# A change to a kernel

A Trainium2 kernel in raw Bass. Each change is traced through the code before it is run; then its result is given, and at the end why.

## The inputs

The reference program's inputs, by name, type and shape:

~~~text
x: float32 [8, 256, 288]
cond_1152: float32 [8, 288]
L0_cond_qkv_w: float32 [288, 864]
L0_cond_qkv_b: float32 [864]
L0_cond_proj_w: float32 [288, 288]
L0_cond_proj_b: float32 [288]
L0_cond_fc1_w: float32 [288, 1152]
L0_cond_fc1_b: float32 [1152]
L0_cond_fc2_w: float32 [1152, 288]
L0_cond_fc2_b: float32 [288]
L0_cond_ada_w: float32 [288, 1728]
L0_cond_ada_b: float32 [1728]
L1_cond_g1: float32 [1]
L1_cond_g2: float32 [1]
L1_cond_qkv_w: float32 [864, 288]
L1_cond_qkv_b: float32 [864]
L1_cond_qg: float32 [1]
L1_cond_kg: float32 [1]
L1_cond_proj_w: float32 [288, 288]
L1_cond_proj_b: float32 [288]
L1_cond_fc1_w: float32 [1152, 288]
L1_cond_fc1_b: float32 [1152]
L1_cond_fc2_w: float32 [288, 1152]
L1_cond_fc2_b: float32 [288]
L1_cond_ada_w: float32 [1728, 288]
L1_cond_ada_b: float32 [1728]
~~~

## The kernel

This version passes the check below. Parts that the changes do not touch are left out, as marked.

~~~python
from contextlib import ExitStack
import numpy as np
import concourse.bass as bass
from concourse import mybir
F32 = mybir.dt.float32
F32R = mybir.dt.float32r
U32 = mybir.dt.uint32
I32 = mybir.dt.int32
ALU = mybir.AluOpType
ACT = mybir.ActivationFunctionType
AX = mybir.AxisListType
P = 128
NB = 8
FREE = 2
TOK = 256
NT = TOK // P
D = 288
H = 16
DH = D // H
F = 4 * D
NM = F // P
# ... lines 22 to 24 left out
BLK = BH * DH
TAILH = H - 2 * BH
TAIL = BLK - TAILH * DH
KSUM = 96
GH = 4
# ... lines 30 to 35 stand in the diff
BIG = 2.0 ** 100
ADA_KIND = 2 * P + 3 * REM
# ... lines 38 to 41 left out
BANK_MAX, BANK_ST, BANK_AV, BANK_A, BANK_C = (0, 1), (2, 3), 4, (5, 6), 7
BANK_F1, BANK_F2 = (0, 1, 2), (3, 4)
def wait(eng, sem, value):
    if isinstance(value, int) and value <= 0:
        return
    eng.wait_ge(sem, value)
def held(eng, value):
    return value if isinstance(value, int) else eng.to_reg(value)
class Batch:
    def __init__(self, layer, pair, offset):
        self.pair, self.par = pair + offset // 2, offset % 2
        self.first = isinstance(self.pair, int) and self.pair == 0 and self.par == 0
# ... lines 54 to 57 left out
        self.layer = layer
# ... lines 59 to 69 left out
def groups_at(layer, st, s, after):
    got = []
    for g in range(NG):
        at = PROB_V[layer] + GROUP_PACE[layer] * g + after
        if at == s and st.has_c:
            got.append((st.c, g))
# ... lines 76 to 97 stand in the diff
    def __init__(self, layer, k, i):
        self.n, self.a, self.b, self.c, self.t = (Batch(layer, k, i + o) for o in (3, 2, 1, 0, -1))
        self.has_n, self.has_a, self.has_b = i + 3 <= 7, 0 <= i + 2 <= 7, 0 <= i + 1 <= 7
        self.has_c, self.has_t = 0 <= i <= 7, i >= 1
def token_group(u, half, c):
    return 16 * half + GH * u + c
def build(nc, A, out):
    with ExitStack() as ctx:
        sb = lambda name, shape, dt=F32: ctx.enter_context(nc.sbuf_tensor(name, shape, dt))
        sem = lambda name: ctx.enter_context(nc.semaphore(name))
# ... lines 108 to 119 left out
        wproj = sb("wproj", [P, 2, NG, D], F32R)
# ... lines 121 to 131 left out
        big = sb("big", [P, 2, 2, H * TOK], F32R)
        stack = big[:, :, :, :].rearrange("p a b (h t) -> p a b h t", h=H)
        flat = big[:, :, :, :].rearrange("p a b c -> p (a b c)")
        w1 = flat[:, 0:5 * F].rearrange("p (k n) -> p k n", k=5)
# ... lines 136 to 142 stand in the diff
            rs = sa("rs", [P, NT, 2 * H])
            rt = sa("rt", [P, NT, 2 * H])
            qk_y = sa("qk_y", [P, 3, 2, TOK])
            qk_hi = sa("qk_hi", [P, 3, 2, TOK], F32R)
            qk_lo = sa("qk_lo", [P, 3, 2, TOK], F32R)
            v_sb = sa("v_sb", [P, 2, NT, H, 32])
            mx = sa("mx", [P, NT, H])
# ... lines 150 to 155 stand in the diff
            o_y = sa("o_y", [P, 2, TOK])
            o_hi = sa("o_hi", [P, 2, NG, TOK], F32R)
# ... lines 158 to 171 stand in the diff
            apart = sd("apart", [TG, 2, TOK])
            apart_r = sd("apart_r", [TG, 2, TOK], F32R)
            c_e = sd("c_e", [P, 3, NB])
            c_t = sd("c_t", [P, 3, NB])
        by_group = lambda rows, par, side, g: big[0:rows, par, side, g::NGT]
# ... lines 177 to 179 left out
        ps = ctx.enter_context(nc.psum_tensor("ps", [P, 8, 512], F32))
        gates_dram = nc.dram_tensor("gates_scratch", (2, NB, 2, D), F32, kind="Internal").ap()
        x_first, x_rest, const_in, ada_in = sem("x_first"), sem("x_rest"), sem("const_in"), sem("ada_in")
        ada_w_in, gain_set = sem("ada_w_in"), sem("gain_set")
# ... lines 184 to 190 stand in the diff
        bn_done, stats_done, var_done, rstd_done = sem("bn_done"), sem("stats_done"), sem("var_done"), sem("rstd_done")
        z_done, zt_ps, y_done = sem("z_done"), sem("zt_ps"), sem("y_done")
        hs_hi, hs_rem, hs_lo = sem("hs_hi"), sem("hs_rem"), sem("hs_lo")
        qk_ps, row_done, v_ps, v_done = sem("qk_ps"), sem("row_done"), sem("v_ps"), sem("v_done")
        vrow_out, v_in, mask_in = sem("vrow_out"), [sem("v_in0"), sem("v_in1")], sem("mask_in")
        apart_rounded = sem("apart_rounded")
        sq_done, ss_done, rs_chain, norm_done = sem("sq_done"), sem("ss_done"), sem("rs_chain"), sem("norm_done")
        qkt_ps, qky_done, qkhi_done, qklo_done = sem("qkt_ps"), sem("qky_done"), sem("qkhi_done"), sem("qklo_done")
        stack_in = [sem("stack_in0"), sem("stack_in1")]
        max_ps, max_done, maxt_ps, negmax_done = sem("max_ps"), sem("max_done"), sem("maxt_ps"), sem("negmax_done")
        maxrow_in = [sem("maxrow_in0"), sem("maxrow_in1")]
        st_ps, exp_done, av_ps, o_done = sem("st_ps"), sem("exp_done"), sem("av_ps"), sem("o_done")
        sum_ps, ln_done, recip_done = sem("sum_ps"), sem("ln_done"), sem("recip_done")
        oy_done, ohi_done, olo_done = sem("oy_done"), sem("ohi_done"), sem("olo_done")
        proj_ps, res_done, x_att = sem("proj_ps"), sem("res_done"), sem("x_att")
        gate_in = [sem("gate_in0"), sem("gate_in1")]
        f1_ps, gelu_done, ghi_done, glo_done = sem("f1_ps"), sem("gelu_done"), sem("ghi_done"), sem("glo_done")
        f2_ps, f2b_done, f2g_done, x_mlp = sem("f2_ps"), sem("f2b_done"), sem("f2g_done"), sem("x_mlp")
        out_done = sem("out_done")
# ... lines 210 to 229 left out
        def stack_count(B, back):
            use = B.pair + 4 * B.layer + (1 if B.par or not back else 0)
            return use * (STACK_DMAS * 16)
# ... lines 233 to 238 left out
        def _(sp):
            x_view = A["x"].rearrange("(k a) (t p) d -> p k a t d", a=2, p=P)
            out_view = out.rearrange("(k a) (t p) d -> p k a t d", a=2, p=P)
            gates_view = gates_dram.rearrange("l (k a) g d -> l k a g d", a=2)
# ... lines 243 to 250 stand in the diff
                        wait(sp, f2g_done, NT * (NB * B.layer - 1 + B.b) if B.layer else 0)
                    else:
                        wait(sp, res_done, (B.n - 1) * NT)
                elif isinstance(B.b, int) and B.b < 2:
                    sp.wait_ge(res_done, NT * (NB * (B.layer + 1) - 1 + B.b))
# ... lines 256 to 260 left out
            def stack_rows(B, side, free):
                made = held(sp, B.n * 3 + (side + 1))
                if side == 0:
                    wait(sp, st_ps, free)
                sp.wait_ge(qkhi_done, made)
                hi = qk_hi[0:BLK, side, :, :].rearrange("p a t -> p (a t)").bitcast(F32)
                lo = qk_lo[0:BLK, side, :, :].rearrange("p a t -> p (a t)").bitcast(F32)
                for r, part in zip((0, 1, 2) if side == 0 else (0, 2, 1), (hi, hi, lo)):
# ... lines 269 to 271 left out
                    sp.dma_start(to.bitcast(F32), part).then_inc(stack_in[B.par], 16)
            def stack_tail(B, free):
                made = held(sp, B.n * 3 + 3)
                wait(sp, st_ps, free)
                sp.wait_ge(qkhi_done, made)
                hi = qk_hi[TAIL:BLK, 2, :, :].bitcast(F32)
                lo = qk_lo[TAIL:BLK, 2, :, :].bitcast(F32)
                to = lambda r, side: stack[DH * r:DH * r + DH, B.par, side, 2 * BH:H, :].bitcast(F32)
                sp.dma_start(to(0, 0), hi[:, 0, :]).then_inc(stack_in[B.par], 16)
                sp.dma_start(to(0, 1), hi[:, 1, :]).then_inc(stack_in[B.par], 16)
                sp.dma_start(to(1, 0), hi[:, 0, :]).then_inc(stack_in[B.par], 16)
                sp.dma_start(to(2, 1), hi[:, 1, :]).then_inc(stack_in[B.par], 16)
                sp.wait_ge(qklo_done, made)
                sp.dma_start(to(2, 0), lo[:, 0, :]).then_inc(stack_in[B.par], 16)
                sp.dma_start(to(1, 1), lo[:, 1, :]).then_inc(stack_in[B.par], 16)
            def max_row(B, half):
                sp.wait_ge(negmax_done, B.n * 2 + (half + 1))
                sp.dma_start(stack[KSUM:KSUM + 1, B.par, 0, 8 * half:8 * half + 8, :].bitcast(F32),
                             negmax[:, half, :].bitcast(F32)).then_inc(maxrow_in[half], 16)
            def v_to_dram(B):
                sp.wait_ge(v_done, (B.n + 1) * NT)
                sp.dma_start(v_dram[B.par].rearrange("(t p) d -> p t d", t=NT), v_rows[:, :, :]
                             ).then_inc(vrow_out, 16)
            def v_to_groups(B):
                sp.wait_ge(vrow_out, (B.n + 1) * 16)
                wait(sp, av_ps, B.n * NG - NG if isinstance(B.n, int) else B.n * NG + (-NG))
                sp.dma_start(v_group[:, B.par, :, 0:DH],
                             v_dram[B.par].rearrange("(j g) (h d) -> h j g d", j=TG, h=H)).then_inc(v_in[B.par], 16)
            def max_row_tok(B):
                sp.wait_ge(negmax_done, B.n * 2 + 2)
                for half in range(2):
                    sp.dma_start(stack[KSUM:KSUM + 1, B.par, 0, 8 * half:8 * half + 8, :].bitcast(F32),
                                 negmax_tok[64 * half:64 * half + 64, :].bitcast(F32)).then_inc(maxrow_in[half], 16)
            def attention(layer):
                def step(k, i):
                    st = Stages(layer, k, i)
                    if layer == 1 and st.has_c:
                        max_row(st.c, 1)
                    if st.has_c:
                        load_gate(st.c, 0)
                    if layer == 1 and st.has_b:
# ... lines 313 to 319 stand in the diff
                    if layer == 0 and st.has_b:
                        max_row_tok(st.b)
                    if st.has_a:
                        stack_tail(st.a, st.c.n * H + H if st.has_c else 0)
# ... lines 324 to 336 stand in the diff
            sp.dma_start(ada_b[:, :, :], A["ada_b"]).then_inc(const_in, 16)
            sp.dma_start(ident[:, :], A["ident"]).then_inc(const_in, 16)
            sp.dma_start(sumsel[:, :], A["sumsel"]).then_inc(const_in, 16)
            sp.dma_start(mask_x[:, :], A["mask_x"]).then_inc(const_in, 16)
            sp.dma_start(mask_w[:, :], A["mask_w"]).then_inc(const_in, 16)
            sp.dma_start(gains[:, :], A["gains"]).then_inc(const_in, 16)
            sp.dma_start(apart[:, :, :], A["apart"]).then_inc(const_in, 16)
            load_weights(0, 0)
            sp.wait_ge(zeroed, 4)
            sp.wait_ge(apart_rounded, 1)
            for par in range(2):
                for side in range(2):
                    sp.dma_start(stack[MROW:MROW + TG, par, side, :, :].bitcast(F32),
                                 apart_r[:, side, :].bitcast(F32).unsqueeze(1).to_broadcast([TG, H, TOK])
# ... lines 351 to 354 left out
            sp.dma_start(ada_w[:, :, :], A["ada_w1"]).then_inc(ada_w_in, 16)
            for layer in range(2):
                sp.wait_ge(ada_rowed, 4 * layer + 4)
                if layer == 1:
                    sp.wait_ge(tanh_done, 1)
                sp.dma_start(gates_dram[layer].rearrange("b g d -> b (g d)"),
# ... lines 361 to 374 stand in the diff
            sp.wait_ge(out_done, 16 * (NB // 2))
        @block.gpsimd
        def _(pool):
# ... lines 378 to 417 left out
            def o_low(B, g):
                pool.wait_ge(ohi_done, B.n * NG + (g + 1))
                pool.tensor_tensor(o_lo[:, B.par, g, :], o_y[:, g % 2, :], o_hi[:, B.par, g, :].bitcast(F32),
                                   ALU.subtract).then_inc(olo_done, 1)
            def add_attention(B, t):
                pool.wait_ge(res_done, B.n * NT + (t + 1))
                xt = x_sb[:, B.pair, B.par, t, :]
                pool.tensor_tensor(xt, xt, res[:, t, :], ALU.add).then_inc(x_att, 1)
            def attention(layer):
                def step(k, i):
                    st = Stages(layer, k, i)
                    for s in range(SLOTS):
                        for g in groups_at(layer, st, s, DIVIDE):
                            o_low(*g)
                        if st.has_n and s == NORM[layer] + 1:
                            norm_scale(st.n, 0)
                        if st.has_n and s == SPLIT_H[layer]:
                            h_lo(st.n, 0)
                        if st.has_t and s - 2 in PROJECT[layer]:
                            add_attention(st.t, PROJECT[layer].index(s - 2))
                        if st.has_a and layer == 1 and s in (7, 8):
# ... lines 439 to 445 stand in the diff
                pool.tensor_tensor(g_lo[:, B.par, 3 * j:3 * j + 3, :], g_y[:, par, :, :],
                                   g_hi[:, B.par, 3 * j:3 * j + 3, :].bitcast(F32), ALU.subtract).then_inc(glo_done, 1)
            def add_mlp(B, t):
                pool.wait_ge(f2g_done, B.n * NT + (t + 1))
# ... lines 450 to 455 stand in the diff
                        norm_scale(d, 1)
                    if 0 <= i + 1 <= 7:
                        g_low(e, 0)
                    if i + 2 <= 7:
                        h_lo(d, 1)
                    if 0 <= i:
                        add_mlp(f, 0)
                    if 0 <= i + 1 <= 7:
                        g_low(e, 1)
# ... lines 465 to 497 stand in the diff
                wait(act, hs_lo, q)
                for blk in range(3):
                    rows = P if blk < 2 else 3 * REM
                    act.wait_ge(zt_ps, q * 2 + (1 if blk < 2 else 2))
                    src = ps[0:rows, BANK_A[0], blk * TOK:(blk + 1) * TOK] if blk < 2 else ps[0:rows, BANK_A[1], 0:TOK]
                    act.activation(y[0:rows, blk, :], src, ACT.Identity,
                                   bias=mod[0:rows, B.layer, 2 * phase, blk, B.pair, B.par:B.par + 1],
                                   scale=mod[0:rows, B.layer, 2 * phase + 1, blk, B.pair, B.par:B.par + 1]
                                   ).then_inc(y_done, 1)
            def qk_out(B, t, side):
                act.wait_ge(qk_ps, B.n * 4 + (2 * t + side + 1))
                if t == 0 and side == 0:
                    wait(act, qkt_ps, B.n * 3)
                bank = BANK_A[side]
                act.activation(qk_row[:, t, side * D:(side + 1) * D], ps[:, bank, 0:D], ACT.Copy
# ... lines 513 to 518 left out
            def heads_out(B, unit):
                act.wait_ge(qkt_ps, B.n * 3 + (unit + 1))
                wait(act, qklo_done, B.n * 3 - 2 + unit if isinstance(B.n, int) else B.n * 3 + (unit - 2))
                rows, bank = BLK, BANK_A[unit % 2]
                if unit < 2:
                    act.activation(qk_y[0:rows, unit, :, :].rearrange("p a t -> p (a t)"), ps[0:rows, bank, :],
                                   ACT.Copy, scale=qk_gain[0:rows, B.layer, unit:unit + 1]).then_inc(qky_done, 1)
# ... lines 526 to 530 left out
            def v_out(B, t):
                act.wait_ge(v_ps, B.n * NT + (t + 1))
                act.wait_ge(av_ps, B.n * NG + (-NG))
                act.activation(v_sb[:, B.par, t, :, 0:DH],
                               ps[:, BANK_A[t], 0:D].rearrange("p (h d) -> p h d", h=H), ACT.Copy).then_inc(v_done, 1)
# ... lines 536 to 540 left out
            def negate_max_tok(B):
                act.wait_ge(max_done, B.n * H + H)
                for half in range(2):
                    wait(act, maxrow_in[half], B.n * 16)
                act.activation(negmax_tok[:, :], mx_tok[:, :], ACT.Copy, scale=-1.0).then_inc(negmax_done, 2)
            def exps_tok(B, e):
                act.wait_ge(st_ps, B.n * H + 2 * e + 2)
                wait(act, av_ps, B.n * NG + (e // 2 - 1))
# ... lines 549 to 551 left out
            def exps(B, h):
                act.wait_ge(st_ps, B.n * H + (h + 1))
                g = h // GH
                wait(act, av_ps, B.n * NG + (g - 1))
                act.activation(prob[:, h % (2 * GH), :, :].rearrange("p a t -> p (a t)"),
                               ps[:, BANK_ST[h % 2], :], ACT.Exp).then_inc(exp_done, 1)
            def o_copy(B, g):
                act.wait_ge(av_ps, B.n * NG + (g + 1))
                wait(act, oy_done, B.n * NG + (g - 1))
                act.activation(o_sb[:, g % 2, :], ps[:, BANK_AV, 0:TOK], ACT.Copy).then_inc(o_done, 1)
            def reciprocals(B, g):
                act.wait_ge(sum_ps, B.n * NG + (g + 1))
                wait(act, recip_done, B.n * NG + g)
                act.activation(lnsum[:, :], ps[:, BANK_C, 0:TOK], ACT.Ln).then_inc(ln_done, 1)
                act.wait_ge(ln_done, B.n * NG + (g + 1))
                wait(act, oy_done, B.n * NG + (g - 1))
                act.activation(recip[:, g % 2, :], lnsum[:, :], ACT.Exp, scale=-1.0).then_inc(recip_done, 1)
            def attention(layer):
                def step(k, i):
                    st = Stages(layer, k, i)
                    if not (i > 1 and isinstance(k, int)) and i != 2:
                        act.preload_act_table_set(LN_SET)
                    for s in range(SLOTS):
                        if st.has_c and layer == 0 and s < 8:
                            exps_tok(st.c, s)
                        if st.has_c and layer == 1:
                            exps(st.c, s)
                        for g in groups_at(layer, st, s, O_COPY):
                            o_copy(*g)
                        for g in groups_at(layer, st, s, RECIP):
                            reciprocals(*g)
                        if st.has_n and s == Z_T[layer] + 1:
                            modulate(st.n, 0)
                        if st.has_a and s - 1 in QK[layer]:
                            t = QK[layer].index(s - 1)
                            qk_out(st.a, t, 0)
                            qk_out(st.a, t, 1)
                        if st.has_a and layer == 1 and s - 2 in QK[layer]:
                            squares(st.a, QK[layer].index(s - 2))
                        if st.has_a and HEADS_T[layer] + 1 <= s < HEADS_T[layer] + 4:
                            heads_out(st.a, s - HEADS_T[layer] - 1)
                        if st.has_b and layer == 1 and s == V[layer] + 1:
                            v_out(st.b, 0)
                            v_out(st.b, 1)
                        if st.has_b and layer == 0 and s == MAX_TOK + 8:
                            negate_max_tok(st.b)
                        if layer == 1 and st.has_c and s == 4:
# ... lines 599 to 605 stand in the diff
                if m % 3 == 0:
                    wait(act, glo_done, B.n * 3 + (j - 1))
                func = ACT.Gelu if B.layer == 0 else ACT.Gelu_apprx_tanh
# ... lines 609 to 629 stand in the diff
            act.wait_ge(ada_rowed, 8)
            gates = ada_row[:, 4 * ADA_KIND:ADA]
            act.activation(gates, gates, ACT.Tanh).then_inc(tanh_done, 1)
# ... lines 633 to 641 stand in the diff
            def split_lo(layer, phase):
# ... lines 643 to 649 stand in the diff
                        dve.scalar_tensor_tensor(out=hi, in0=hi.bitcast(F32), scalar=mask_w[:, 0:1], in1=raw,
                                                 op0=ALU.mult, op1=ALU.add).then_inc(w_lo, 1)
            def stats(B, phase):
                q = q_of(B, phase)
                if phase == 1:
                    dve.wait_ge(x_att, (B.n + 1) * NT + FREE)
# ... lines 656 to 678 left out
                        ins.then_inc(z_done, 1)
# ... lines 680 to 685 stand in the diff
                dve.wait_ge(hs_hi, q + 1)
                rem = hs[:, B.par, 2, :]
                dve.scalar_tensor_tensor(out=rem, in0=rem.bitcast(F32), scalar=mask_x[:, 0:1], in1=y[:, 2, :],
                                         op0=ALU.mult, op1=ALU.add).then_inc(hs_rem, 1)
            def v_out(B, t):
                dve.wait_ge(v_ps, B.n * NT + (t + 1))
                wait(dve, vrow_out, B.n * 16)
                dve.tensor_copy(v_rows[:, t, :], ps[:, BANK_A[t], 0:D]).then_inc(v_done, 1)
            def head_sums(B, t):
# ... lines 695 to 698 left out
                for side in range(2):
                    dve.tensor_reduce(ss[:, t, side * H:side * H + 2 * BH].rearrange("p (b h) -> p b h", b=2),
# ... lines 701 to 727 left out
            def qk_high(B, unit):
                rows = BLK
                dve.wait_ge(qky_done, B.n * 3 + (unit + 1))
                if unit == 0:
                    first = isinstance(B.n, int) and B.n == 0
                    if not first:
                        other = 1 - B.par
                        dve.wait_ge(stack_in[other], stack_count(B, -1))
                dve.tensor_copy(qk_hi[0:rows, unit, :, :], qk_y[0:rows, unit, :, :]).then_inc(qkhi_done, 1)
            def head_max(B, h):
                dve.wait_ge(max_ps, B.n * H + (h + 1))
# ... lines 739 to 742 left out
            def group_max(B, e):
                dve.wait_ge(max_ps, B.n * H + 2 * e + 2)
# ... lines 745 to 749 left out
            def divide(B, g):
                G = B.n * NG
                dve.wait_ge(recip_done, G + (g + 1))
                wait(dve, olo_done, G + (g - 1))
                dve.tensor_tensor(o_y[:, g % 2, :], o_sb[:, g % 2, :], recip[:, g % 2, :], ALU.mult).then_inc(oy_done, 1)
                dve.wait_ge(oy_done, G + (g + 1))
                if g == 0:
                    wait(dve, proj_ps, B.n * NT - NT if isinstance(B.n, int) else B.n * NT + (-NT))
                dve.tensor_copy(o_hi[:, B.par, g, :], o_y[:, g % 2, :]).then_inc(ohi_done, 1)
            def gated(B, t):
# ... lines 760 to 764 left out
                dve.wait_ge(x_att, B.n * NT + (t + 1 - NT + FREE))
                dve.tensor_tensor(res[:, t, :], ps[:, BANK_C, 0:D], gate[:, B.par, :], ALU.mult).then_inc(res_done, 1)
            def attention(layer):
                def step(k, i):
                    st = Stages(layer, k, i)
                    for s in range(SLOTS):
                        if st.has_n and s == NORM[layer]:
                            if layer == 0 and i == -1:
                                dve.wait_ge(x_rest, 16 * (NB // 2 - 1))
                            stats(st.n, 0)
                        if st.has_n and s == NORM[layer] + 2:
                            normalize(st.n, 0)
                        for g in groups_at(layer, st, s, DIVIDE):
                            divide(*g)
                        if st.has_n and s == SPLIT_H[layer]:
                            h_hi(st.n, 0)
                        if st.has_t and s - 1 in PROJECT[layer]:
                            gated(st.t, PROJECT[layer].index(s - 1))
                        if st.has_b and layer == 0 and s == V[layer] + 1:
                            v_out(st.b, 0)
                            v_out(st.b, 1)
                        if st.has_a and layer == 1 and s - 3 in QK[layer]:
                            head_sums(st.a, QK[layer].index(s - 3))
                        if st.has_a and layer == 1 and s == 6:
                            rsqrt_heads(st.a, [(st.b, h) for h in max_heads(6) + max_heads(7)] if st.has_b else [])
                        if st.has_a and HEADS_T[layer] + 2 <= s < HEADS_T[layer] + 5:
                            qk_high(st.a, s - HEADS_T[layer] - 2)
                        if st.has_b and layer == 0 and MAX_TOK <= s < MAX_TOK + 8:
                            group_max(st.b, s - MAX_TOK)
# ... lines 794 to 800 stand in the diff
                    wait(dve, f2_ps, B.n * NT - NT if isinstance(B.n, int) else B.n * NT + (-NT))
                par = (B.par + j) % 2
                dve.tensor_copy(g_hi[:, B.par, 3 * j:3 * j + 3, :], g_y[:, par, :, :]).then_inc(ghi_done, 1)
            def bias_gate(B, t):
# ... lines 805 to 807 left out
                if t == 0:
                    dve.wait_ge(b2_in, 16 * (B.layer + 1))
                    dve.wait_ge(x_att, NT * NB * (B.layer + 1) + FREE)
                wait(dve, x_mlp, B.n * NT - NT + t + 1 if isinstance(B.n, int) else B.n * NT + (t + 1 - NT))
                dve.tensor_tensor(res[:, t, :], ps[:, BANK_F2[t], 0:D], b2[:, :], ALU.add).then_inc(f2b_done, 1)
# ... lines 813 to 828 stand in the diff
                    if 0 <= i:
                        bias_gate(f, 0)
                    if 0 <= i + 1 <= 7:
# ... lines 832 to 838 stand in the diff
            dve.wait_ge(const_in, 16 * 7)
# ... lines 840 to 848 left out
            split_lo(0, 0)
            for layer in range(2):
# ... lines 851 to 859 left out
                for kind in range(4):
                    for blk in range(3):
# ... lines 862 to 864 left out
                        src = ps[0:rows, 4 * layer, at:at + NB]
                        if kind % 2 == 0:
                            ins = dve.tensor_copy(o, src)
                        elif layer == 0:
                            ins = dve.tensor_scalar(o, src, 1.0, None, ALU.add)
                        else:
                            ins = dve.tensor_scalar(o, src, 1.0, gains[0:rows, kind // 2:kind // 2 + 1], ALU.add, ALU.mult)
                ins.then_inc(mod_set, 1)
# ... lines 873 to 885 stand in the diff
            def transpose_z(B, phase):
# ... lines 887 to 892 stand in the diff
                                           z[:, t, blk * P:(blk + 1) * P], ident[:, :])
# ... lines 894 to 913 left out
            def v_product(B, t):
                rows_product(BANK_A[t], B, t, wqkv, slice(2 * D, 3 * D)).then_inc(v_ps, 1)
# ... lines 916 to 935 left out
            def max_scores(B, h):
                if h == 0:
                    pe.wait_ge(stack_in[B.par], stack_count(B, 0))
                wait(pe, max_done, B.n * H + (h - 1))
# ... lines 940 to 944 left out
            def max_scores_tok(B, e):
                if e == 0:
                    pe.wait_ge(stack_in[B.par], stack_count(B, 0))
                wait(pe, max_done, B.n * H + 2 * e - 2)
# ... lines 949 to 953 left out
            def scores_tok(B, e):
# ... lines 955 to 957 left out
                wait(pe, exp_done, B.n * H + 2 * e - 2)
# ... lines 959 to 962 left out
                ins.then_inc(st_ps, 2)
            def prob_v_tok(B, u):
                pe.wait_ge(exp_done, B.n * H + GH * (u + 1))
                wait(pe, o_done, B.n * NG + u)
# ... lines 967 to 975 left out
                ins.then_inc(av_ps, 1)
            def transpose_max(B, half):
                pe.wait_ge(max_done, B.n * H + 8 * (half + 1))
# ... lines 979 to 982 left out
            def scores(B, h):
                if h % 8 == 0:
                    pe.wait_ge(maxrow_in[h // 8], B.n * 16 + 16)
                wait(pe, exp_done, B.n * H + (h - 1))
# ... lines 987 to 1005 left out
            def project(B, t):
                if t == 0:
                    pe.wait_ge(ohi_done, (B.n + 1) * NG)
                    pe.wait_ge(olo_done, (B.n + 1) * NG)
# ... lines 1010 to 1016 left out
            def attention(layer):
                def step(k, i):
                    st = Stages(layer, k, i)
                    a, b, c, t_ = st.a, st.b, st.c, st.t
                    def free_a(stage):
# ... lines 1022 to 1035 left out
                        elif layer == 1:
                            if st.has_b:
                                pe.wait_ge(v_done, b.n * NT + NT)
                            elif st.has_n:
                                pe.wait_ge(y_done, (st.n.qa + 1) * 3)
                    def free_c(stage, part):
                        if layer == 0:
                            if stage == "project":
                                pe.wait_ge(*((ln_done, (t_.n + 1) * NG) if part == 0 else (res_done, t_.n * NT + 1)))
                            elif part == 0:
                                if st.has_t:
                                    pe.wait_ge(res_done, (t_.n + 1) * NT)
                            else:
                                pe.wait_ge(ln_done, c.n * NG + part)
                        elif stage == "project":
                            if st.has_c:
                                pe.wait_ge(ln_done, c.n * NG + part + 1)
                            else:
                                pe.wait_ge(*((ln_done, (t_.n + 1) * NG) if part == 0 else (res_done, t_.n * NT + 1)))
                        elif part == 0:
                            wait(pe, ln_done, c.n * NG)
                        elif part == 3:
                            pe.wait_ge(ln_done, t_.n * NG + 3)
                        elif st.has_t:
                            pe.wait_ge(res_done, t_.n * NT + part)
                        else:
                            pe.wait_ge(ln_done, c.n * NG + part)
                    for s in range(SLOTS):
# ... lines 1064 to 1100 left out
                        if layer == 1 and st.has_c and s == 3:
                            wait(pe, o_done, c.n * NG)
                            transpose_max(c, 1)
                        if layer == 1 and st.has_b and s == 11:
# ... lines 1105 to 1111 stand in the diff
                    pe.wait_ge(hs_lo, B.qm + 1)
                wait(pe, gelu_done, B.n * NM + (m - 2))
# ... lines 1114 to 1118 left out
                ins.then_inc(f1_ps, 1)
            def fc2(B, t):
# ... lines 1121 to 1123 left out
                wait(pe, f2b_done, B.n * NT - NT + t + 1 if isinstance(B.n, int) else B.n * NT + (t + 1 - NT))
                tok, n = slice(t * P, (t + 1) * P), 0
                for m in range(NM):
                    for g, w in ((g_hi, 0), (g_hi, 1), (g_lo, 0)):
                        ins = pe.matmul(ps[:, BANK_F2[t], 0:D], g[:, B.par, m, tok], w2[:, w, m, :],
                                        start=(n == 0), stop=(n == 3 * NM - 1))
# ... lines 1130 to 1135 stand in the diff
                        pe.wait_ge(w_lo, chunk_end(layer, 1))
                    if 0 <= i + 1 <= 7:
                        for m in range(5):
                            fc1(e, m)
                    if i + 2 <= 7:
                        transpose_z(d, 1)
                    if 0 <= i:
                        fc2(f, 0)
                    if 0 <= i + 1 <= 7:
                        for m in range(5, NM):
# ... lines 1146 to 1152 stand in the diff
                w = ADA // 4
                for c in range(4):
# ... lines 1155 to 1169 left out
            for layer in range(2):
                pe.wait_ge(w_lo, chunk_end(layer, 0))
                pe.wait_ge(v_ones, layer + 1)
                if layer == 0:
# ... lines 1174 to 1181 stand in the diff
    from concourse.bass_utils import run_bass_kernel_spmd as run
    a = {k: np.asarray(v) for k, v in inputs.items()}
    f32 = np.float32
    def blocks(w):
        t = np.zeros((P, 3, w.shape[1]), f32)
# ... lines 1187 to 1190 left out
    order = [h * DH + d for blk in (range(0, 2 * BH, 2), range(1, 2 * BH, 2), range(2 * BH, H)) for d in range(DH) for h in blk]
# ... lines 1192 to 1197 left out
    for layer in range(2):
# ... lines 1199 to 1232 left out
    A = {k: nc.dram_tensor(f"in_{k}", v.shape, F32, kind="ExternalInput").ap() for k, v in ins.items()}
# ... lines 1234 to 1237 left out
~~~

## The check

Each version is built for the chip and then run in the instruction-level simulator with its race detector on. The run must end, and the outputs must be finite and agree with the reference within bounds. A version can fail by a data race, a semaphore race, a deadlock, NaN or inf, wrong values, a read of memory that it has not written, or a refusal by the build. The simulator fills memory that was never written with NaN and refuses most reads of bytes that still belong to an earlier tile.

## Change 1, to the kernel above

~~~diff
--- before.py
+++ after.py
@@ -30,6 +30,7 @@
 NG = H // GH
 SLOTS = 16
 TG = TOK // 32
+STAGES = 4
 STACK_DMAS = 12
 NGT = TOK // TG
 MROW = 3 * DH
@@ -76,22 +77,25 @@
         if at == s + SLOTS and st.has_t:
             got.append((st.t, g))
     return got
-def attention_steps(eng, step):
-    for i in (-3, -2, -1, 0):
+def attention_steps(eng, step, first):
+    for i in range(first, 1):
         step(0, i)
     with eng.Fori(0, 2) as k:
         for i in (1, 2):
             step(k, i)
-    for i in (5, 6, 7, 8):
+    for i in (5, 6, 7):
         step(0, i)
-def mlp_steps(eng, step):
-    for i in (-2, -1, 0, 1):
+def mlp_steps(eng, step, tail, ahead):
+    step(0, -2)
+    tail()
+    for i in (-1, 0, 1):
         step(0, i)
     with eng.Fori(0, 2) as k:
         for i in (2, 3):
             step(k, i)
-    for i in (6, 7):
-        step(0, i)
+    step(0, 6)
+    ahead()
+    step(0, 7)
 def max_heads(s):
     return [h for h in range(H) if 4 + h * 12 // H == s]
 class Stages:
@@ -136,7 +140,6 @@
         w2 = flat[:, 5 * F:5 * F + 2 * NM * D].rearrange("p (s m n) -> p s m n", s=2, m=NM)
         with ExitStack() as at:
             sa = lambda name, shape, dt=F32: at.enter_context(nc.sbuf_tensor(name, shape, dt))
-            prob = sa("prob", [P, 2 * GH, NT, TOK])
             qk_row = sa("qk_row", [P, NT, 2 * D])
             sq = sa("sq", [P, 2 * D])
             ss = sa("ss", [P, NT, 2 * H])
@@ -150,6 +153,7 @@
             negmax = sa("negmax", [8, 2, TOK], F32R)
             mx_tok = sa("mx_tok", [P, NGT])
             negmax_tok = sa("negmax_tok", [P, NGT], F32R)
+            prob = sa("prob", [P, 2 * GH, NT, TOK])
             o_sb = sa("o_sb", [P, 2, TOK])
             lnsum = sa("lnsum", [P, TOK])
             recip = sa("recip", [P, 2, TOK])
@@ -158,14 +162,14 @@
             o_lo = sa("o_lo", [P, 2, NG, TOK], F32R)
         with ExitStack() as ml:
             sm = lambda name, shape, dt=F32: ml.enter_context(nc.sbuf_tensor(name, shape, dt))
-            stage = sm("stage", [P, 2, F])
+            stage = sm("stage", [P, STAGES, F])
             b2 = sm("b2", [P, D])
             g_y = sm("g_y", [P, 2, 3, TOK])
             g_hi = sm("g_hi", [P, 2, NM, TOK], F32R)
             g_lo = sm("g_lo", [P, 2, NM, TOK], F32R)
         with ExitStack() as ad:
             sd = lambda name, shape, dt=F32: ad.enter_context(nc.sbuf_tensor(name, shape, dt))
-            stage_again = sd("stage_again", [P, 2, F])
+            stage_again = sd("stage_again", [P, STAGES, F])
             ada_w = sd("ada_w", [P, 3, ADA])
             ada_row = sd("ada_row", [NB, ADA])
             ada_b = sd("ada_b", [NB, 2, ADA])
@@ -184,7 +188,7 @@
         const_set, c_chain, v_ones = sem("const_set"), sem("c_chain"), sem("v_ones")
         ada_ps, ada_rowed, ada_tr, mod_set = sem("ada_ps"), sem("ada_rowed"), sem("ada_tr"), sem("mod_set")
         tanh_done, gates_out = sem("tanh_done"), sem("gates_out")
-        w_in = [sem("w_in0"), sem("w_in1")]
+        w_in = [sem(f"w_in{k}") for k in range(STAGES)]
         w_hi, w_lo = sem("w_hi"), sem("w_lo")
         b2_in = sem("b2_in")
         zeroed = sem("zeroed")
@@ -243,8 +247,8 @@
             def load_weights(layer, phase):
                 for c, (src, hi, _lo) in enumerate(chunks(layer, phase)):
                     k = chunk_base(layer, phase) + c
-                    wait(sp, w_lo, k - 1)
-                    sp.dma_start(stage[:, k % 2, 0:src.shape[1]], src).then_inc(w_in[k % 2], 16)
+                    wait(sp, w_lo, k - STAGES + 1)
+                    sp.dma_start(stage[:, k % STAGES, 0:src.shape[1]], src).then_inc(w_in[k % STAGES], 16)
             def load_gate(B, phase):
                 if phase == 0:
                     if isinstance(B.b, int) and B.b < 2:
@@ -313,7 +317,7 @@
                         max_row(st.b, 0)
                     if st.has_a:
                         if i == -2:
-                            sp.wait_ge(zeroed, 6 if layer == 0 else 10)
+                            sp.wait_ge(zeroed, 6 if layer == 0 else 9)
                         full = H if layer == 0 else 2 * BH
                         stack_rows(st.a, 0, st.c.n * H + full if st.has_c else 0)
                         stack_rows(st.a, 1, 0)
@@ -324,13 +328,25 @@
                     if layer == 0 and st.has_b:
                         v_to_dram(st.b)
                         v_to_groups(st.b)
-                attention_steps(sp, step)
+                    if i == 7:
+                        for par in range(2):
+                            sp.wait_ge(stack_in[par], STACK_DMAS * 16 * (NB // 2) * (layer + 1))
+                        sp.wait_ge(vrow_out, NB * 16)
+                        load_weights(layer, 1)
+                        sp.dma_start(b2[:, :], A[f"b2{layer}"]).then_inc(b2_in, 16)
+                return step
             def mlp(layer):
+                tail = lambda: attention(layer)(0, 8)
+                def ahead():
+                    if layer == 0:
+                        attention(1)(0, -3)
                 def step(k, i):
                     if i >= 0:
                         f = Batch(layer, k, i)
                         load_gate(f, 1)
-                mlp_steps(sp, step)
+                    if layer == 0 and i == 6:
+                        load_weights(1, 0)
+                mlp_steps(sp, step, tail, ahead)
             sp.dma_start(c_t[:, :, :], A["c_t"]).then_inc(ada_in, 16)
             sp.dma_start(ada_w[:, :, :], A["ada_w0"]).then_inc(ada_w_in, 16)
             sp.dma_start(x_sb[:, 0, :, :, :], x_view[:, 0, :, :, :]).then_inc(x_first, 16)
@@ -361,14 +377,8 @@
                              ada_row[:, 4 * ADA_KIND:ADA]).then_inc(gates_out, 16)
                 sp.wait_ge(gates_out, 16 * (layer + 1))
             for layer in range(2):
-                attention(layer)
-                sp.wait_ge(av_ps, NG * NB * (layer + 1))
-                load_weights(layer, 1)
-                sp.wait_ge(x_att, NT * NB * (layer + 1) + FREE)
-                sp.dma_start(b2[:, :], A[f"b2{layer}"]).then_inc(b2_in, 16)
+                attention_steps(sp, attention(layer), -3 if layer == 0 else -2)
                 mlp(layer)
-                if layer == 0:
-                    load_weights(1, 0)
             for k in range(NB // 2):
                 sp.wait_ge(x_mlp, NT * (NB + 2 * k + 2))
                 sp.dma_start(out_view[:, k, :, :, :], x_sb[:, k, :, :, :]).then_inc(out_done, 16)
@@ -439,7 +449,7 @@
                             qk_norm(st.a, s - 7)
                         if st.has_a and HEADS_T[layer] + 2 <= s < HEADS_T[layer] + 5:
                             qk_low(st.a, s - HEADS_T[layer] - 2)
-                attention_steps(pool, step)
+                return step
             def g_low(B, j):
                 pool.wait_ge(ghi_done, B.n * 3 + (j + 1))
                 par = (B.par + j) % 2
@@ -450,6 +460,10 @@
                 xt = x_sb[:, B.pair, B.par, t, :]
                 pool.tensor_tensor(xt, xt, res[:, t, :], ALU.add).then_inc(x_mlp, 1)
             def mlp(layer):
+                tail = lambda: attention(layer)(0, 8)
+                def ahead():
+                    if layer == 0:
+                        attention(1)(0, -3)
                 def step(k, i):
                     d, e, f = Batch(layer, k, i + 2), Batch(layer, k, i + 1), Batch(layer, k, i)
                     if i + 2 <= 7:
@@ -465,33 +479,41 @@
                         g_low(e, 2)
                     if 0 <= i:
                         add_mlp(f, 1)
-                mlp_steps(pool, step)
+                mlp_steps(pool, step, tail, ahead)
             pool.sem_inc(x_att, FREE)
             pool.memset(floor[:, 0, :], EPS0).then_inc(const_set, 1)
             pool.memset(neg_half[:, :], -0.5).then_inc(const_set, 1)
             pool.wait_ge(const_set, 2)
+            for par in range(2):
+                for side in range(2):
+                    pool.memset(big[:, par, side, :].bitcast(F32), 0.0).then_inc(zeroed, 1)
+            pool.wait_ge(zeroed, 4)
+            for par in range(2):
+                pool.memset(big[KSUM:KSUM + 1, par, 1, :].bitcast(F32), 1.0).then_inc(zeroed, 1)
+                pool.wait_ge(zeroed, 5 + par)
             for layer in range(2):
                 if layer == 1:
                     pool.wait_ge(f2_ps, NT * NB)
-                for par in range(2):
-                    if layer == 0:
-                        pool.memset(big[:, par, 0, :].bitcast(F32), 0.0).then_inc(zeroed, 1)
-                    pool.memset(big[:, par, 1, :].bitcast(F32), 0.0).then_inc(zeroed, 1)
-                pool.wait_ge(zeroed, 4 if layer == 0 else 8)
-                for par in range(2):
-                    pool.memset(big[KSUM:KSUM + 1, par, 1, :].bitcast(F32), 1.0).then_inc(zeroed, 1)
-                    pool.wait_ge(zeroed, (4 if layer == 0 else 8) + par + 1)
-                attention(layer)
+                    pool.memset(big[:, 0, 1, :].bitcast(F32), 0.0).then_inc(zeroed, 1)
+                    pool.wait_ge(zeroed, 8)
+                    pool.memset(big[KSUM:KSUM + 1, 0, 1, :].bitcast(F32), 1.0).then_inc(zeroed, 1)
+                    pool.wait_ge(zeroed, 9)
+                attention_steps(pool, attention(layer), -3 if layer == 0 else -2)
+                if layer == 0:
+                    pool.wait_ge(st_ps, NB * H)
+                    pool.wait_ge(olo_done, NB * NG)
+                    pool.memset(big[32:64, 1, 1, :].bitcast(F32), 0.0).then_inc(zeroed, 1)
+                    pool.wait_ge(zeroed, 7)
                 mlp(layer)
         @block.scalar
         def _(act):
             def split_hi(layer, phase):
-                if phase == 1:
-                    act.wait_ge(av_ps, NG * NB * (layer + 1))
                 for c, (src, hi, _lo) in enumerate(chunks(layer, phase)):
                     k = chunk_base(layer, phase) + c
-                    act.wait_ge(w_in[k % 2], 16 * (k // 2 + 1))
-                    act.activation(hi, stage[:, k % 2, 0:src.shape[1]], ACT.Copy).then_inc(w_hi, 1)
+                    act.wait_ge(w_in[k % STAGES], 16 * (k // STAGES + 1))
+                    if phase == 1:
+                        act.wait_ge(st_ps, (NB * (layer + 1) - (1 if c < 3 else 0)) * H)
+                    act.activation(hi, stage[:, k % STAGES, 0:src.shape[1]], ACT.Copy).then_inc(w_hi, 1)
             def modulate(B, phase):
                 q = q_of(B, phase)
                 wait(act, hs_rem, q)
@@ -599,7 +621,7 @@
                             negate_max(st.c, 1)
                         if layer == 1 and st.has_b and s == 12:
                             negate_max(st.b, 0)
-                attention_steps(act, step)
+                return step
             def gelus(B, m):
                 j = m // 3
                 act.wait_ge(f1_ps, B.n * NM + (m + 1))
@@ -609,21 +631,26 @@
                 act.activation(g_y[:, (B.par + j) % 2, m % 3, :], ps[:, BANK_F1[m % 3], 0:TOK], func
                                ).then_inc(gelu_done, 1)
             def mlp(layer):
+                tail = lambda: attention(layer)(0, 8)
+                def ahead():
+                    if layer == 0:
+                        attention(1)(0, -3)
                 def step(k, i):
                     d, e = Batch(layer, k, i + 2), Batch(layer, k, i + 1)
                     if i == -2:
+                        modulate(d, 1)
                         split_hi(layer, 1)
-                    if i == -1:
-                        act.wait_ge(x_att, NT * NB * (layer + 1) + FREE)
+                    if layer == 0 and i == 6:
+                        split_hi(1, 0)
                     if 0 <= i + 1 <= 7:
                         for m in range(5):
                             gelus(e, m)
-                    if i + 2 <= 7:
+                    if -2 < i and i + 2 <= 7:
                         modulate(d, 1)
                     if 0 <= i + 1 <= 7:
                         for m in range(5, NM):
                             gelus(e, m)
-                mlp_steps(act, step)
+                mlp_steps(act, step, tail, ahead)
             act.wait_ge(ada_in, 16)
             act.activation(c_e[:, :, :], c_t[:, :, :], ACT.Exp, scale=-1.0).then_inc(c_chain, 1)
             split_hi(0, 0)
@@ -633,9 +660,8 @@
             act.wait_ge(gates_out, 32)
             for layer in range(2):
                 if layer == 1:
-                    split_hi(1, 0)
                     act.wait_ge(x_mlp, NT * NB)
-                attention(layer)
+                attention_steps(act, attention(layer), -3 if layer == 0 else -2)
                 mlp(layer)
         @block.vector
         def _(dve):
@@ -643,7 +669,7 @@
                 for c, (src, hi, lo) in enumerate(chunks(layer, phase)):
                     k = chunk_base(layer, phase) + c
                     dve.wait_ge(w_hi, k + 1)
-                    raw = stage[:, k % 2, 0:src.shape[1]]
+                    raw = stage[:, k % STAGES, 0:src.shape[1]]
                     if lo is not None:
                         dve.tensor_tensor(lo, raw, hi.bitcast(F32), ALU.subtract).then_inc(w_lo, 1)
                     else:
@@ -680,6 +706,10 @@
             def h_hi(B, phase):
                 q = q_of(B, phase)
                 dve.wait_ge(y_done, (q + 1) * 3)
+                if phase == 1 and isinstance(B.b, int) and B.b < 2:
+                    dve.wait_ge(v_ps, (B.layer + 1) * NB * NT)
+                if phase == 0 and B.layer == 1 and isinstance(B.b, int) and B.b < 2:
+                    dve.wait_ge(f1_ps, NM * (NB - 1 + B.b))
                 if phase == 0:
                     wait(dve, v_ps, B.n * NT - NT if isinstance(B.n, int) else B.n * NT + (-NT))
                 dve.tensor_copy(hs[:, B.par, 0:3, :], y[:, :, :]).then_inc(hs_hi, 1)
@@ -794,7 +824,7 @@
                         if st.has_b and layer == 1 and not (st.has_a and s in (6, 7)):
                             for h in max_heads(s):
                                 head_max(st.b, h)
-                attention_steps(dve, step)
+                return step
             def g_high(B, j):
                 dve.wait_ge(gelu_done, B.n * NM + 3 * (j + 1))
                 if j == 0:
@@ -813,16 +843,25 @@
                 dve.wait_ge(f2b_done, B.n * NT + (t + 1))
                 dve.tensor_tensor(res[:, t, :], res[:, t, :], gate[:, B.par, :], ALU.mult).then_inc(f2g_done, 1)
             def mlp(layer):
+                tail = lambda: attention(layer)(0, 8)
+                def ahead():
+                    if layer == 0:
+                        attention(1)(0, -3)
                 def step(k, i):
                     d, e, f = Batch(layer, k, i + 2), Batch(layer, k, i + 1), Batch(layer, k, i)
                     if i + 2 <= 7:
                         stats(d, 1)
                         normalize(d, 1)
                     if i == -2:
+                        h_hi(d, 1)
                         split_lo(layer, 1)
+                    if layer == 0 and i == 6:
+                        split_lo(1, 0)
                     if 0 <= i + 1 <= 7:
+                        if i == -1:
+                            dve.wait_ge(x_att, NT * NB * (layer + 1) + FREE)
                         g_high(e, 0)
-                    if i + 2 <= 7:
+                    if -2 < i and i + 2 <= 7:
                         h_hi(d, 1)
                     if 0 <= i + 1 <= 7:
                         g_high(e, 1)
@@ -832,7 +871,7 @@
                         g_high(e, 2)
                     if 0 <= i:
                         bias_gate(f, 1)
-                mlp_steps(dve, step)
+                mlp_steps(dve, step, tail, ahead)
             dve.memset(y[:, 2, :], 1.0).then_inc(gain_set, 1)
             dve.memset(qk_gain[:, 0, 0:1], float(DH) ** -0.5)
             dve.memset(qk_gain[:, 0, 1:2], 1.0).then_inc(gain_set, 1)
@@ -873,13 +912,12 @@
             dve.wait_ge(gates_out, 32)
             for layer in range(2):
                 if layer == 1:
-                    split_lo(1, 0)
                     dve.wait_ge(x_mlp, NT * NB)
                 dve.memset(v_sb[:, :, :, :, DH + 1:32].rearrange("p a t h e -> p (a t h) e"), 0.0)
                 dve.memset(v_sb[:, :, :, :, DH:DH + 1].rearrange("p a t h e -> p (a t h) e"), 1.0).then_inc(v_ones, 1)
                 if layer == 0:
                     dve.wait_ge(x_first, 16)
-                attention(layer)
+                attention_steps(dve, attention(layer), -3 if layer == 0 else -2)
                 mlp(layer)
         @block.tensor
         def _(pe):
@@ -887,6 +925,8 @@
                 q = q_of(B, phase)
                 pe.wait_ge(z_done, q * 4 + 4)
                 wait(pe, y_done, q * 3)
+                if phase == 1 and isinstance(B.b, int) and B.b == 0:
+                    pe.wait_ge(v_done, (B.layer + 1) * NB * NT)
                 for blk in range(2):
                     for t in range(NT):
                         ins = pe.transpose(ps[:, BANK_A[0], blk * TOK + t * P:blk * TOK + (t + 1) * P],
@@ -1105,7 +1145,7 @@
                             if st.has_c:
                                 pe.wait_ge(o_done, c.n * NG + 2)
                             transpose_max(b, 0)
-                attention_steps(pe, step)
+                return step
             def fc1(B, m):
                 if m == 0:
                     pe.wait_ge(hs_rem, B.qm + 1)
@@ -1130,6 +1170,10 @@
                         n += 1
                 ins.then_inc(f2_ps, 1)
             def mlp(layer):
+                tail = lambda: attention(layer)(0, 8)
+                def ahead():
+                    if layer == 0:
+                        attention(1)(0, -3)
                 def step(k, i):
                     d, e, f = Batch(layer, k, i + 2), Batch(layer, k, i + 1), Batch(layer, k, i)
                     if i == -1:
@@ -1146,7 +1190,7 @@
                             fc1(e, m)
                     if 0 <= i:
                         fc2(f, 1)
-                mlp_steps(pe, step)
+                mlp_steps(pe, step, tail, ahead)
             pe.wait_ge(c_chain, 4)
             for layer in range(2):
                 pe.wait_ge(ada_w_in, 16 * (layer + 1))
@@ -1174,8 +1218,7 @@
                     pe.wait_ge(mask_in, 16 * 4)
                 if layer == 1:
                     pe.wait_ge(f2b_done, NT * NB)
-                attention(layer)
-                pe.wait_ge(res_done, NT * NB * (layer + 1))
+                attention_steps(pe, attention(layer), -3 if layer == 0 else -2)
                 mlp(layer)
 def kernel(**inputs):
     import concourse.bacc as bacc
~~~

### Trace

1. Diff in order, without judgement.
- `STAGES = 4`: staging slots and `w_in` semaphores go from 2 to 4.
- `attention_steps` takes `first` and ends at i=7. `mlp_steps` runs -2, `tail()` (attention step 8), -1..6, `ahead()` (layer-1 attention step -3), 7.
- `prob` moves behind `negmax_tok`; `stage` and `stage_again` double.
- SP: `load_weights` gates on `w_lo` at k-3. Phase 1 weights and b2 load in attention step 7; layer-1 phase 0 weights load at MLP step 6. The layer-1 `zeroed` target is 9.
- Pool: memsets of `big` are regrouped, and one on `big[32:64,1,1]` is added behind `st_ps` and `olo_done`.
- Act: `split_hi` waits on `st_ps` per chunk. `modulate(d, 1)` goes before `split_hi`, and the `av_ps` and `x_att` waits go.
- DVE: `h_hi` gains `v_ps` and `f1_ps` waits, the splits move, and `x_att` is waited on before `g_high`.
- PE: `transpose_z` gains a `v_done` wait, and the `res_done` wait before `mlp` goes.

2. Aliased bytes per partition. Attention: qk_row 0-4608, sq to 6912, ss/rs/rt to 7680, qk_y to 13824, qk_hi to 19968, qk_lo to 26112, v_sb to 34304, mx, negmax, mx_tok and negmax_tok to 36736, prob to 53120, o_sb to 55168, lnsum to 56192, recip to 58240, o_y to 60288, o_hi to 68480, o_lo to 76672. MLP: stage 0-18432, b2 to 19584, g_y to 25728, g_hi to 44160, g_lo to 62592. Ada: stage_again 18432, ada_w to 42240, ada_row to 50176, ada_b to 66048, and 70336 in all. The largest of these regions is still attention at 76672, so no growth shows.

3. Does the step 7 load overwrite live bytes? Stage and b2 cover qk_row through most of qk_hi. SP first waits on both `stack_in` at 12*16*4*(layer+1), which is every stack DMA of the layer. Before the last ones SP passed `qkhi_done` and `qklo_done`, so qk_y, qk_row and the norm scratch upstream are consumed. The Trainium skill's DMA page says only a full count proves landing, and these are full totals. The tail's v_sb, prob and o_* start at 26112, above 19584.

4. Slots. Chunk k overwrites k-4, whose `split_lo` raised `w_lo` to k-3, and the wait is `k - STAGES + 1` = k-3. The act wait is `16 * (k // STAGES + 1)` on slot k%4. Both counts fit.

5. Is `big` free for the MLP weights? Flat ranges: par0 0-8192, par1 side0 8192-12288, par1 side1 12288-16384. w1 ends at 5760, in par0. w2 hi is 5760-8352 and lo 8352-10944. w1 has five planes: two hi/lo pairs and the masked remainder, which makes three chunks. For c<3 in layer 0 the wait is `st_ps` 112, all scores of batch 6, the last par0 user. Later chunks wait for 128. DVE follows through `w_hi`. The definition of `chunks` is left out, but this size count agrees with c<3.

6. `zeroed`: 4 memsets, then 5 and 6 for the ones rows, 7 after attention 0, 8 and 9 at layer 1. SP waits for 4, 6 and 9. Is par1 side1 still usable in layer 1? The weights end at 10944, so it is never overlaid. Mask rows 54-61 lie inside the memset of 32:64, rows below 54 are rewritten by stack DMAs, and row 96 keeps 1.0. The start at 32 with 32 rows is a quadrant. Side 0 keeps finite old data against zero rows. The par0 side1 memset waits for `f2_ps` 16, the last weight read.

7. Can Pool deadlock? It waits for `olo_done` 32 before `mlp(0)`, and the tail is inside `mlp(0)`. If any batch 7 `o_low` of layer 0 fell in step 8, Pool would hang. PROB_V, GROUP_PACE and DIVIDE are left out. Printed evidence: layer-0 exps occupy s=0..7 of c. `free_c` in layer 0 uses `c.n` for sum parts 1 to 3, whereas layer 1 uses `t_.n` for part 3. Layer-0 sums therefore lie in c's own step, and projects of t come before the first sum. That points to layer-0 divides ending before slot 16, but DIVIDE itself is unseen. No printed line shows a hang.

8. Order at the seam. All engines run attention 7, MLP -2, tail. PE's `transpose_z(0,1)` needs DVE normalize and `v_done` 16, from batch 7's V copies in step 6. Act modulates, then splits; its `st_ps` 128 comes from PE step 7, fed by act exps already issued. SP is inside `load_weights`, fed by `w_lo` from DVE's split, which waits only on `w_hi`. SP's step 7 gate load was issued earlier, and the tail needs nothing from SP. No cycle appears.

9. PSUM. `fc1` writes banks 0-2. PE waits on `w_lo` first, which follows act's exps (bank 2) and DVE's max reads (0, 1). `fc2` uses 3 and 4 at i=0, after act's tail copies through gelus. Bank 7 loses its `res_done` wait, but the MLP has no bank 7 write, and PE waits for `f2b_done` 16 before layer-1 sums, behind DVE's tail `gated`. Banks 5 and 6 are held by `v_done` and `y_done`.

10. MLP buffers over attention data. Gelu writes g_y (19584 up) after `f1_ps`, hence after `w_lo`, `w_in` and the stack drain. `g_high` writes over v_sb and prob after `gelu_done`, hence after PE's tail, and DVE holds `x_att` as well. g_lo follows `ghi_done`, and batch 7's project has finished.

11. `hs`. Phase 1 batches 0 and 1 wait for every `v_ps`. Layer-1 batch 0 is par 0 and waits for `f1_ps` 9*7=63, batches 0..6; batch 1 waits for 72. Both match the last reader of that parity.

12. `ahead`: does DVE read layer-1 x before `add_mlp` wrote it? The `x_mlp` 16 wait now comes later. In step 6 `bias_gate` waited for `x_mlp` 12-2+1=11, then 12, so batch 0 (count 2) is complete. Phase 1 batch 7 ran at i=5, so normalisation order stays monotone. The table preload inside `ahead` precedes step 7, which has no gelus.

13. Layer-1 weights at MLP step 6: act and DVE overwrite wqkv and wproj. Act has consumed `f1_ps` of batches issued after PE's tail, so old reads are done. SP loads gate 6 before blocking on `w_lo`. Phase 1 gate 0 waits for `res_done` 14, batch 6 of the same parity. v_sb's layer-1 memset sits behind `x_mlp` 16, past g_hi's last read.

14. Weighing: no certain fault was found. The riskiest new access is the step 7 stage DMA over qk_hi, closed by the full `stack_in` waits. The remaining exposure is Pool's `olo_done` wait, which depends on unseen slot constants and would be a hang. The forecast is that the version passes.

Verdict before the run: it passes the check (chance of passing: 80 in 100).

### Result

The version passed the check.

## Why change 1 passed

A near version failed with a data race:

~~~text
RaceCondition: Serialization hazard (Pool instruction with Q7 core 2 writing SBUF partitions 32-47 then Pool instruction with Q7 core 0 writing SBUF partitions 32-47): the earlier instruction is Pool instruction #107 and engine Pool is only synchronized with Pool instructions through #105 when the current instruction issues; two Q7 cores both reading, or both writing, the same 16 SBUF partitions at the same time can corrupt data and hang the Pool engine (seen on trn2 hardware). Make the Pool engine wait for the earlier instruction's completion before it issues the current one.
Earlier instruction:
[cut]
~~~

From that version to this one:

~~~diff
--- before.py
+++ after.py
@@ -310,10 +310,4 @@
                 def step(k, i):
                     st = Stages(layer, k, i)
-                    if i == 7:
-                        for par in range(2):
-                            sp.wait_ge(stack_in[par], STACK_DMAS * 16 * (NB // 2) * (layer + 1))
-                        sp.wait_ge(vrow_out, NB * 16)
-                        load_weights(layer, 1)
-                        sp.dma_start(b2[:, :], A[f"b2{layer}"]).then_inc(b2_in, 16)
                     if layer == 1 and st.has_c:
                         max_row(st.c, 1)
@@ -335,4 +329,10 @@
                         v_to_dram(st.b)
                         v_to_groups(st.b)
+                    if i == 7:
+                        for par in range(2):
+                            sp.wait_ge(stack_in[par], STACK_DMAS * 16 * (NB // 2) * (layer + 1))
+                        sp.wait_ge(vrow_out, NB * 16)
+                        load_weights(layer, 1)
+                        sp.dma_start(b2[:, :], A[f"b2{layer}"]).then_inc(b2_in, 16)
                 return step
             def mlp(layer):
@@ -502,4 +502,5 @@
                 if layer == 0:
                     pool.wait_ge(st_ps, NB * H)
+                    pool.wait_ge(olo_done, NB * NG)
                     pool.memset(big[32:64, 1, 1, :].bitcast(F32), 0.0).then_inc(zeroed, 1)
                     pool.wait_ge(zeroed, 7)
~~~

The place where it could most easily have broken is Pool's new `pool.memset(big[32:64, 1, 1, :].bitcast(F32), 0.0)`.

Pool's Q7 cores are counted from the operand's start partition. In this memset core 0 therefore writes partitions 32-47. In a 128-partition Pool instruction starting at 0, such as `o_low`, core 2 writes them. The GPSIMD page adds that completion does not hold back the next Pool instruction and that consecutive ones are no barrier between cores. Being on one queue is thus not enough.

The line that keeps it right is `pool.wait_ge(olo_done, NB * NG)`, which is 8 * 4 = 32, every layer-0 `o_low` completed. The near version lacks it. The other lines that differ only move SP's step 7 weight load behind its row and gate DMAs; they order no Pool instruction against another, so they cannot remove this message. Its `pool.wait_ge(st_ps, NB * H)` counts PE's scores and does not cover Pool's last layer-0 `o_low`s. The message fits: core 2 then core 0 on partitions 32-47, with #107 outstanding and Pool synchronized only through #105. It does not name the pair, but the only Pool line added counts `o_low` and stands directly before this memset, the only printed Pool operand that starts at partition 32. The deciding rule comes from the message.

After the memset, `pool.wait_ge(zeroed, 7)` holds Pool until it completes, before later start-0 work. The `KSUM` memsets are bracketed by `zeroed` waits in the same way.

On a chip. No chip run of this version is shown, and a pass in the simulator leaves that open.

The trace in hindsight. Step 7 came nearest: it read the `olo_done` 32 wait, but only as a possible hang, never as the fence between Pool's cores. Step 6 checked the new memset's rows and "The start at 32 with 32 rows is a quadrant", and did not ask which core writes them. Step 14 ranks "the step 7 stage DMA over qk_hi" as the riskiest new access; the near run points to the memset at partition 32. The recounted byte offsets, `st_ps` 112, `zeroed` 7 to 9, `f1_ps` 63 and `x_mlp` 11 and 12 all hold. Step 7 rested on left-out DIVIDE, PROB_V and GROUP_PACE, and step 5 on left-out `chunks`. The pass settles step 7's doubt: the wait does not hang.

To carry over. When a change adds or moves a Pool instruction whose operand starts at a nonzero partition, map its Q7 cores from that start and check for a wait on the completion of the preceding Pool instruction touching those partitions, and again before the next one.
